# A change to a kernel

A Trainium2 kernel in raw Bass. Each change is traced through the code before it is run; then its result is given, and at the end why.

## The inputs

From the reference program:

~~~python
kernel_name = 'mk_hybrid_d1_jaxref_r8_972ff3'
~~~

The reference program's inputs, by name, type and shape:

~~~text
L0_attn_a_query: float32 [4, 512, 128]
L0_attn_a_W_qkv: float32 [384, 128]
L0_attn_a_b_qkv: float32 [384]
L0_attn_a_W_out: float32 [128, 128]
L0_attn_a_b_out: float32 [128]
L0_attn_a_weight_q: float32 [16, 3, 8]
L0_attn_a_weight_v: float32 [16, 3, 8]
L0_attn_b_Wq: float32 [128, 128]
L0_attn_b_bq: float32 [128]
L0_attn_b_Wk: float32 [128, 128]
L0_attn_b_bk: float32 [128]
L0_attn_b_Wv: float32 [128, 128]
L0_attn_b_bv: float32 [128]
L0_attn_b_Wo: float32 [128, 128]
L0_attn_b_bo: float32 [128]
L0_attn_b_Ws: float32 [16, 128]
L0_attn_b_bs: float32 [16]
L0_ffn_Wg: float32 [128, 8]
L0_ffn_W1: float32 [8, 128, 256]
L0_ffn_W2: float32 [8, 256, 128]
~~~

## The kernel

This version passes the check below. Parts that the changes do not touch are left out, as marked.

~~~python
from contextlib import ExitStack
import concourse.bass as bass
from concourse import mybir
F32 = mybir.dt.float32
F16 = mybir.dt.float16
BF16 = mybir.dt.bfloat16
ALU = mybir.AluOpType
ACT = mybir.ActivationFunctionType
AX_X = mybir.AxisListType.X
P = 128
B, L, D = 4, 512, 128
T = L // P
H, DH = 16, 8
GROUPS, HG = 4, 4
E, HID = 8, 256
HALVES = HID // P
# ... lines 17 to 23 stand in the diff
KG0, KS0 = L, L + N_GLOBAL
PAIR_KEYS, TOP_KEYS = slice(L, L + 2 * N_GLOBAL), slice(L + 2 * N_GLOBAL, L + 2 * N_GLOBAL + K_TOP)
SPREADS = HG + HG // 2
TAKEN = -3.0e38
OFF = -1.0e30
SHIFT = 24
LOCAL, GLOBAL, TOP = range(3)
BANDS = [(0, 16, 0), (16, 32, 1), (32, 64, 2), (64, 128, None)]
GPAIR = 2
UNITS_Q = HG * (T + 1) + HG // GPAIR
GLOBAL_W, TOP_W = HG * T, HG * T + HG // GPAIR
UNITS = HG * T + HG + HG // 2
ROWS = T + 2
# ... lines 37 to 39 left out
SCORE_RING = 3
PART = DH + 1
NG = B * GROUPS
# ... lines 43 to 45 left out
    def link(self, ins):
        self.n += 1
        ins.then_inc(self.sem, 1)
        self.eng.wait_ge(self.sem, self.n)
# ... lines 50 to 74 left out
def row_of(unit):
    g, u = divmod(unit, UNITS)
    return g * ROWS + min(u // HG, T + 1)
NORM_AT, KV_AT, AGAIN_AT = 9, 13, 20
# ... lines 79 to 85 stand in the diff
IN_RING, Y_RING = 8, 4
# ... lines 87 to 91 left out
        self.tag, self.first, self.count = tag, first, count
# ... lines 93 to 101 left out
LATE = Wave("late", 0, 3)
PAIRS = EARLY.first * E
NT_EARLY, NT = EARLY.nt, LATE.nt
# ... lines 105 to 108 left out
TABLE_PAIR = {11: (0, 1), 12: (2,)}
# ... lines 110 to 117 stand in the diff
NORMS_C = {(0, 4): 2, (0, 7): 3}
# ... lines 119 to 131 left out
ROUTES = {(8, 7): 0, (12, 7): 1, (14, 6): 2}
# ... lines 133 to 139 stand in the diff
    for a in range(2, B):
        step = n + 1 - A_PERIOD * (a - 2)
        if (a, step) != (2, 0) and 0 <= step < 7:
            yield step, a
def shared_bank_uses():
    order = [("qk", 0), ("qk", 1), ("kv", 0), ("again", 0)]
    for g in range(NG):
        at = {NORM_AT: ("norm", g - 1)} if g else {KV_ONE: ("kv", 1)}
        if g + 2 < NG:
            at[qk_at(g)], at[KV_AT] = ("qk", g + 2), ("kv", g + 2)
# ... lines 150 to 156 stand in the diff
            if (g, u) in ROUTES:
                at[u] = ("route", ROUTES[g, u])
# ... lines 159 to 171 left out
    middle, last = first + (TILES_BESIDE[m] + 1) // 2, first + TILES_BESIDE[m]
# ... lines 173 to 177 left out
def build(nc, x, w_qv, w_out, haar, haar_inv, chan, rows, w_gate, w1, w2, w_qkv, w_s, w_o,
          ident, band_q, band_k, tri, iota, tie, kshift, out):
    ctx = ExitStack()
    with ctx:
        def sb(name, shape, dt=F32):
            return ctx.enter_context(nc.sbuf_tensor(name, shape, dt))
# ... lines 184 to 186 left out
        WOUT = sb("WOUT", [P, D])
# ... lines 188 to 200 stand in the diff
        BANDK = sb("BANDK", [P, 2, P], BF16)
        POS = sb("POS", [P, T, P])
        BANDK32, TRI32 = (POS[:, 2 * n:2 * n + 2, :].rearrange("p t s -> p (t s)") for n in range(2))
        SUM2 = sb("SUM2", [P, T * HG, DH])
        IOTA32 = SUM2[:, :, :].rearrange("p n d -> p (n d)")
        IDB = sb("IDB", [P, P], BF16)
        IDH = sb("IDH", [P, P], F16)
        TRI = sb("TRI", [P, 2, P], BF16)
        IOTA = sb("IOTA", [P, P], BF16)
        TIE = sb("TIE", [P, E, E])
        KSH = sb("KSH", [P, 3])
        WPROD = sb("WPROD", [P, 3])
        BQV = sb("BQV", [P, 2])
        HALF = sb("HALF", [P, T])
        ZERO = sb("ZERO", [P, 1])
        MEAN_C = sb("MEAN_C", [P, 2, T])
        X = sb("X", [P, B * T, D])
        XNT_ALL = sb("XNT_ALL", [P, B * L])
        COMB = sb("COMB", [P, B * T, E])
        QKV = sb("QKV", [P, B * T, 3 * D])
# ... lines 221 to 227 left out
        HXT = sb("HXT", [P, L])
        QS = sb("QS", [P, L])
        VS = sb("VS", [P, L])
        PR = sb("PR", [P, L])
# ... lines 232 to 235 left out
        GP = sb("GP", [P, T, E])
# ... lines 237 to 253 stand in the diff
        KZ_LATER = [[sb(f"KZ{n}{i}", [P, L]) for i in range(HG)] for n in "BC"]
        KZ = [[r[:, :].bitcast(F16) for r in (QS, VS, PR, HXT)],
              *([r[:, :].bitcast(F16) for r in later] for later in KZ_LATER)]
        VSEL = [sb(f"VSEL{n}", [P, HG, SLOT]) for n in range(3)]
# ... lines 258 to 277 left out
        GW, GK, GS = (small[:, n * T * E:(n + 1) * T * E].rearrange("p (t e) -> p t e", t=T) for n in range(3))
# ... lines 279 to 295 stand in the diff
        XROW["early"] = early[:, 0:2 * EARLY.jt * ROW_W].rearrange("p (k j c) -> p k j c", k=2, j=EARLY.jt)
# ... lines 297 to 300 left out
        early = early[:, (2 + Y_RING) * P:]
# ... lines 302 to 307 stand in the diff
        UP_BANK, DOWN_BANK = BANK[0:2], BANK[2:4]
# ... lines 309 to 312 left out
        MISC = BANK[7]
# ... lines 314 to 328 stand in the diff
        S = {n: sem(n) for n in names}
        F = [{n: sem(f"ffn{f}_{n}") for n in ("up", "relu", "square", "square_act", "down", "acc")}
             for f in range(2)]
        R = {w.tag: {n: sem(f"{w.tag}_{n}") for n in
# ... lines 333 to 337 left out
        Y_OUT = {w.tag: [R[w.tag][f"y_out{n}"] for n in range(Y_RING)] for w in (EARLY, LATE)}
# ... lines 339 to 348 stand in the diff
        def free(*use):
            return USES[use]
        def seq(b):
            return slice(b * T, (b + 1) * T)
        def cols(b, t=None):
            return slice(b * L, (b + 1) * L) if t is None else slice(b * L + t * P, b * L + (t + 1) * P)
# ... lines 355 to 369 left out
        def norm_tile(n, b, t):
# ... lines 371 to 375 left out
                return XN[("c", "c", "g", "t")[b]][:, t, :]
# ... lines 377 to 384 stand in the diff
        @block.sync
        def _(sp):
            sp.dma_start(X[:, seq(0), :], x[:, seq(0), :]).then_inc(S["x0_in"], 16)
            sp.dma_start(X[:, seq(1), :], x[:, seq(1), :]).then_inc(S["x1_in"], 16)
# ... lines 389 to 391 left out
            for dst, src in ((ROW[:, :], rows), (WOUT[:, :], w_out),
                             (HINV[:, :], haar_inv), (IDENT[:, :], ident), (WG[:, :], w_gate),
                             (TIE[:, :, :], tie)):
                sp.dma_start(dst, src).then_inc(S["first_in"], 16)
            for b in range(2, B):
# ... lines 397 to 404 stand in the diff
# ... lines 405 to 416 left out
            def spread_top(g):
# ... lines 418 to 423 stand in the diff
# ... lines 424 to 445 left out
            sp.wait_ge(S["a_x1"], B)
            for n in range(NT_EARLY):
                if n % READ == 0:
                    read = tile_numbers(EARLY, n)
# ... lines 450 to 455 stand in the diff
            results(EARLY)
# ... lines 457 to 462 stand in the diff
                sp.wait_ge(S["misc_free"], free("kv", g) + 1)
                spread_top(g)
            sp.wait_ge(R["late"]["table"], 1)
            sp.wait_ge(R["late"]["scattered"], 16 * 2 * LATE.jt)
# ... lines 467 to 486 left out
        def _(pool):
            steps = Steps(pool, S["pool_step"])
# ... lines 489 to 504 left out
            def stacks(b):
                qst, kst = QST[b % 2], KST[b % 2]
                q, k = heads(QKV[:, seq(b), 0:D]), heads(QKV[:, seq(b), D:2 * D])
                if b >= 2:
                    pool.wait_ge(S["misc_full"], full("again", (b - 1) * GROUPS - 1))
                    nc.gpsimd.memset(qst[:, :, :, SHIFT:SHIFT + 3], 0.0)
# ... lines 511 to 530 stand in the diff
                pool.wait_ge(S["att_done"], g)
                link(nc.gpsimd.tensor_tensor(VG[64:128, b, :], VG[64:128, b, :], ROW[64:128, 3 * D:4 * D], ALU.add))
                nc.gpsimd.tensor_tensor(x, x, ROW[:, D:4 * D].unsqueeze(1).to_broadcast([P, T, 3 * D]), ALU.add).then_inc(S["c_bias"], 1)
            def global_values(b):
# ... lines 535 to 537 left out
                pair = vgz[:, :, :].rearrange("p (m two) c -> p m two c", two=2)
# ... lines 539 to 553 stand in the diff
                c = g % GROUPS * HG * DH
                o = AT[:, :, c:c + HG * DH].rearrange("p t (i d) -> p t i d", i=HG)
                two = SUM2[:, :, :].rearrange("p (t i) d -> p t i d", t=T)
                third = NRM[:, :, 2, :].rearrange("p (t i) d -> p t i d", t=T)
                nc.gpsimd.tensor_tensor(o, two, third, ALU.add).then_inc(S["att_done"], 1)
# ... lines 559 to 586 left out
# ... lines 587 to 593 stand in the diff
            nc.gpsimd.tensor_copy(IDB[:, :], IDENT[:, :])
            nc.gpsimd.tensor_copy(IDH[:, :], IDENT[:, :]).then_inc(S["consts_ready"], 1)
# ... lines 596 to 618 left out
# ... lines 619 to 634 stand in the diff
                        with_bias(a, 4).then_inc(S["t_xb"], 1)
                b = g // GROUPS
                for a in range(WAVE):
                    if (g, a) in ((6, 0), (10, 1), (13, 2)):
# ... lines 639 to 659 stand in the diff
            attended(NG - 1)
# ... lines 661 to 665 left out
        def _(act):
# ... lines 667 to 694 left out
            def c_turned(c):
# ... lines 696 to 698 left out
                else:
                    act.wait_ge(S["c_t"], c + 1)
                    nc.scalar.copy(XNT_ALL[:, cols(c)], turn_bank(c)[:, :]).then_inc(S["c_t_s"], 1)
            def scores_out(w):
                if w:
                    act.wait_ge(S["misc_full"], full("score"))
# ... lines 705 to 712 stand in the diff
                    nc.scalar.activation(ATT[:, :], MISC[:, :], ACT.Copy, scale=1.0 / 3.0).then_inc(S["misc_free"], 1)
                elif k == 2:
                    act.wait_ge(S["misc_full"], full("tail", b, 2))
# ... lines 716 to 801 left out
            def value_first_parts(b):
                if b >= 2:
                    act.wait_ge(S["pv_done"], (b - 1) * GROUPS * ROWS)
                elif b == 0:
# ... lines 806 to 812 stand in the diff
                last = zero(st[:].rearrange("p t h c -> p (t h c)").bitcast(F32))
            last.then_inc(S["act_zero1"], 1)
# ... lines 815 to 884 left out
            for g in range(NG):
                b = g // GROUPS + 1
                for u in range(UNITS):
# ... lines 888 to 899 left out
# ... lines 900 to 906 stand in the diff
                    kind, *which = C_AT.get((g, u - 1), ("none",))
# ... lines 908 to 938 left out
        def _(dve):
# ... lines 940 to 1016 left out
            def table(w, part):
# ... lines 1018 to 1035 left out
                else:
                    link(nc.vector.tensor_tensor(ts, tile, ts, ALU.subtract))
# ... lines 1038 to 1049 stand in the diff
            def row_numbers(w):
# ... lines 1051 to 1106 left out
            def tail(b, k):
# ... lines 1108 to 1116 left out
                elif k == 3:
                    dve.wait_ge(S["misc_full"], full("tail", b, 3))
                    gate_differences(MISC[:, 0:T * E].rearrange("p (t e) -> p t e", t=T), S["misc_free"])
# ... lines 1120 to 1154 stand in the diff
                qst, h = QST[g // GROUPS % 2], g % GROUPS * HG + i
                dve.wait_ge(S["p1_done"], v + 1)
                if t < T:
                    lo, hi = key_range(t)
# ... lines 1159 to 1182 left out
            def maxima(units):
                for v in units:
                    g, w = divmod(v, UNITS_Q)
                    maximum(g, w)
# ... lines 1187 to 1256 left out
            for i in range(NT_EARLY):
# ... lines 1258 to 1294 stand in the diff
                        row_numbers(LATE)
                    if (g, u) in SLOTS_AT:
# ... lines 1297 to 1299 left out
                        dve.wait_ge(S["misc_free"], free("route", a) + 1)
                        places_of_rows(LATE, a)
                    if (g, u) in TABLE_STEPS:
# ... lines 1303 to 1312 stand in the diff
                        tail(NORMS[g, u], 2)
# ... lines 1314 to 1320 stand in the diff
# ... lines 1321 to 1353 left out
        def _(pe):
# ... lines 1355 to 1495 left out
            def keep_busy(bank, n):
                zeros = W12[:, E, :].bitcast(F16)
                for _ in range(n):
                    mm(bank[:, :], zeros[:, 0:P], zeros[:, 0:L], start=True, stop=True)
            def transpose_again(g):
# ... lines 1501 to 1523 stand in the diff
                if v >= SCORE_RING:
                    pe.wait_ge(S["max_done"], v - SCORE_RING + 1)
                bank = P1_BANK[v % SCORE_RING]
                q, k = QT1[g % 2], KZ[g % 3][i]
                if t < T:
                    if w == 0:
                        pe.wait_ge(S["misc_free"], free("qk", g) + 1)
                        pe.wait_ge(KEYS_IN[g % 2], spread_done(g))
                    lo, hi = key_range(t)
                    last = mm(bank[:, 0:(hi - lo) * P], q[:, t * P:(t + 1) * P], k[:, lo * P:hi * P], start=True, stop=True)
                elif t == T:
                    if i == 0:
                        pe.wait_ge(TOP_KEYS_IN[g % 2], top_spread_done(g))
                    for s in range(T):
                        last = mm(bank[:, s * K_TOP:(s + 1) * K_TOP], q[:, s * P:(s + 1) * P], k[:, TOP_KEYS], start=True, stop=True)
                else:
                    for s in range(T):
                        last = mm(bank[:, s * GPAIR * N_GLOBAL:(s + 1) * GPAIR * N_GLOBAL], q[:, s * P:(s + 1) * P], k[:, PAIR_KEYS],
                                  start=True, stop=True)
                last.then_inc(S["p1_done"], 1)
# ... lines 1544 to 1564 left out
            def pv(g, r):
# ... lines 1566 to 1571 stand in the diff
                for n in range(HG):
                    h = g % GROUPS * HG + n
                    out_n = OUT_BANK[32 * n:32 * n + 32, :]
                    if r < T:
                        pt = PT[(u + n) % PT_RING]
                        lo, hi = key_range(r)
# ... lines 1578 to 1586 left out
            def norm(g):
# ... lines 1588 to 1591 left out
                last.then_inc(S["misc_full"], 1)
            def sel_scores(w):
# ... lines 1594 to 1611 stand in the diff
# ... lines 1612 to 1624 left out
            keep_busy(UP_BANK[1], 2)
# ... lines 1626 to 1632 stand in the diff
                b, e = divmod(n, E)
# ... lines 1634 to 1685 left out
            pe.wait_ge(R["early"]["tile_y"], NT_EARLY)
            pe.wait_ge(S["c_stored"], 2 * (T + 1))
# ... lines 1688 to 1706 stand in the diff
# ... lines 1707 to 1710 left out
            for g in range(NG):
                for u in range(UNITS):
# ... lines 1713 to 1722 left out
# ... lines 1723 to 1729 stand in the diff
                    elif kind == "score":
                        sel_scores(1)
# ... lines 1732 to 1740 stand in the diff
                        a = ROUTES[g, u]
# ... lines 1742 to 1752 stand in the diff
# ... lines 1753 to 1777 left out
                    pe.wait_ge(R["late"]["tile_y"], NT)
# ... lines 1779 to 1800 left out
    chan = np.zeros((P, 10), f32)
# ... lines 1802 to 1807 left out
    w_s = np.zeros((D, SLOT), f32)
# ... lines 1809 to 1817 left out
    band_q = np.concatenate([np.where(j < i, OFF, 0), 0 * i, np.where(j > i, OFF, 0)], 1).astype(f32)
# ... lines 1819 to 1822 left out
    kshift = np.zeros((P, 3), f32)
# ... lines 1824 to 1845 left out
~~~

## The check

Each version is built for the chip and then run in the instruction-level simulator with its race detector on. The run must end, and the outputs must be finite and agree with the reference within bounds. A version can fail by a data race, a semaphore race, a deadlock, NaN or inf, wrong values, a read of memory that it has not written, or a refusal by the build. The simulator fills memory that was never written with NaN and refuses most reads of bytes that still belong to an earlier tile.

## Change 1, to the kernel above

~~~diff
--- before.py
+++ after.py
@@ -17,7 +17,12 @@
 N_GLOBAL = 64
 K_TOP = L // 4
 ROUNDS = K_TOP // 8
+PICKS = 3 * ROUNDS - 1
+REST = 16 * (11 + P // H)
+LH = L // 2
 SLOT = 32
+K_W = SLOT // 2
+KV_W = K_W + DH
 LN_EPS = 1e-5
 SCALE = float(1.0 / (DH ** 0.5))
 KW = L + N_GLOBAL + K_TOP
@@ -79,7 +84,7 @@
 KV_ONE = 2
 PAIR = 2
 ROWS_SEL = PAIR * SLOT
-MORE_ROUNDS = {(g, u) for g in range(1, 5) for u in (1, 4, 7, 11, 12, 17, 20)} | {(5, u) for u in (1, 2, 3, 5)}
+MORE_ROUNDS = {(g, u) for g in range(1, 5) for u in range(0, UNITS, 2)} | {(5, u) for u in (0, 2, 4)}
 A_PERIOD = 3
 LANE_BEFORE = {2: 0, 3: 2}
 GATE_SPREAD = ((0, 1, 2, 3, 4, 5),)
@@ -110,8 +115,8 @@
 C_PAIR = 8
 ZERO_PAIR = {2: (1, 0), 3: (1, 1), 4: (1, 2), 5: (1, 3), 6: (0, 0), 7: (0, 1), 8: (0, 2), 9: (0, 3)}
 C_TILE, SCORES_TILE, QKV_TILE, QK_TILE, VALUE_TILE = 2, 3, 7, {5: 0, 6: 1}, 4
-ROUNDS_TILE = {i: 1 + (i + 1) % 2 if i < 13 else 2 for i in range(4, NT_EARLY - 1)}
-VALUES_TILE = {7: (0, 1), 11: (2,), 15: (3,)}
+ROUNDS_TILE = {i: 2 if i < 12 else 3 for i in range(4, NT_EARLY - 1)}
+ROWS_TILE, STORE_TILE = 7, 12
 C_AT = {(0, 11): ("turn", 2), (0, 16): ("turn", 3), (0, 18): ("score",),
         (1, 6): ("qkv", 2, 0), (1, 17): ("qkv", 2, 1), (2, 6): ("qkv", 2, 2), (2, 17): ("qkv", 2, 3),
         (3, 6): ("qkv", 3, 0), (3, 17): ("qkv", 3, 1), (4, 6): ("qkv", 3, 2), (6, 7): ("qkv", 3, 3)}
@@ -133,7 +138,7 @@
 SLOTS_AT = {(8, 8): 0, (12, 8): 1, (14, 7): 2}
 TABLE_STEPS = {(14, 11): 0, (14, 14): 1, (14, 17): 2}
 SCATTERS = {9: (0, range(0, 4)), 10: (0, range(4, 8)), 13: (1, range(0, 8)), 14: (2, range(0, 8))}
-SEL_GROUP, SEL_AT, POS_AT = 5, 7, 11
+SEL_GROUP, SEL_AT = 5, 7
 def a_steps(n):
     if n < 2:
         yield 5 + n, 1
@@ -150,7 +155,7 @@
         if g + 1 < NG:
             at[AGAIN_AT] = ("again", g + 1)
         if g == SEL_GROUP:
-            at[SEL_AT], at[POS_AT] = ("sel",), ("pos",)
+            at[SEL_AT] = ("sel",)
         for u in range(UNITS):
             if (g, u) in TAILS:
                 at[u] = ("tail", *TAILS[g, u])
@@ -188,13 +193,15 @@
         HAAR = sb("HAAR", [P, P])
         HINV = sb("HINV", [P, P])
         CHAN = sb("CHAN", [P, 10])
+        BS = sb("BS", [P, 2])
+        PLACE = sb("PLACE", [P, B * H])
         ROW = sb("ROW", [P, 5 * D])
         WG = sb("WG", [P, E])
         W12 = sb("W12", [P, E + 1, HID + HALVES * D])
         W1 = W12[:, 0:E, 0:HID]
         W2 = W12[:, 0:E, HID:].rearrange("p e (h d) -> p e h d", h=HALVES)
         WQKV = sb("WQKV", [P, 3 * D])
-        WS = sb("WS", [P, SLOT])
+        WS = sb("WS", [P, SLOT + H])
         WO = sb("WO", [P, D])
         IDENT = sb("IDENT", [P, P])
         BANDQ = sb("BANDQ", [P, 3 * P])
@@ -237,17 +244,23 @@
         GT = sb("GT", [P, T, E, E])
         GQ = sb("GQ", [P, T, E, E])
         GR = sb("GR", [P, T, E])
-        SC = sb("SC", [P, L])
-        SW = sb("SW", [P, L])
-        M8 = sb("M8", [P, 8])
-        SEL = sb("SEL", [P, T, P], BF16)
+        SC = sb("SC", [P, LH])
+        SW = sb("SW", [P, LH])
+        BEST = sb("BEST", [P, 2, K_TOP])
+        FOUND = sb("FOUND", [P, K_TOP], mybir.dt.uint32)
+        TSEB = sb("TSEB", [P, 2, K_TOP])
+        HALF_B = sb("HALF_B", [P, 2, PAIR, H])
+        FIRST_HALF = sb("FIRST_HALF", [P, PAIR, H])
+        TOKEN = sb("TOKEN", [P, PAIR, H])
+        CHOSEN = sb("CHOSEN", [P, B * H], mybir.dt.uint32)
         QST = [sb(f"QST{n}", [P, T, H, SLOT], F16) for n in range(2)]
         KST = [sb(f"KST{n}", [P, T, H, SLOT], F16) for n in range(2)]
         V32 = [sb(f"V32{n}", [P, T, H, SLOT]) for n in range(2)]
-        VR = sb("VR", [P, T, H, DH])
-        V3 = [sb(f"V3{n}", [P, T, H, 3, DH], BF16) for n in range(2)]
+        KV = sb("KV", [P, T, H, KV_W])
+        GOT = [sb(f"GOT{n}", [P, HG, KV_W]) for n in range(2)]
+        GOT_K = [sb(f"GOT_K{n}", [P, HG, K_W]) for n in range(2)]
         VGZ = [sb(f"VGZ{n}", [P, H, SLOT]) for n in range(2)]
-        OH = [sb(f"OH{n}", [P, HG, T, P], BF16) for n in range(2)]
+        ROOM = [sb(f"ROOM{n}", [P, 2 * L]) for n in range(2)]
         QT1 = [sb(f"QT1{n}", [P, L], F16) for n in range(2)]
         QT2 = [sb(f"QT2{n}", [P, L], F16) for n in range(2)]
         KALL = [sb(f"KALL{n}", [P, KW], F16) for n in range(2)]
@@ -279,17 +292,16 @@
         NTE, FIRST, LAST, COUNT = (small[:, P + n * E:P + (n + 1) * E] for n in range(4))
         TE, TS = (small[:, 2 * P + n * NT:2 * P + (n + 1) * NT] for n in range(2))
         QKV_A, QKV_B = (QKV[:, lo:hi, :].rearrange("p n c -> p (n c)") for lo, hi in ((0, LATE.jt), (LATE.jt, B * T)))
-        OH_FREE = [oh[:].rearrange("p h t q -> p (h t q)").bitcast(F32) for oh in OH]
         XROW = {"late": QKV_A[:, 0:2 * LATE.jt * ROW_W].rearrange("p (k j c) -> p k j c", k=2, j=LATE.jt)}
         QKV_A = QKV_A[:, 2 * LATE.jt * ROW_W:]
         YST = {"late": [QKV_A[:, n * D:(n + 1) * D] for n in range(Y_RING)]}
         XTS = {"late": [QKV_B[:, IN_RING * ROW_W + n * P:IN_RING * ROW_W + (n + 1) * P] for n in range(2)]}
         TR = {"late": [QKV_A[:, Y_RING * P + n * HID:Y_RING * P + (n + 1) * HID] for n in range(2)]}
         XT_IN = {"late": [QKV_B[:, n * ROW_W:(n + 1) * ROW_W] for n in range(IN_RING)]}
-        TH = {"late": [OH_FREE[0][:, n * HID:(n + 1) * HID] for n in range(2)]}
+        TH = {"late": [ROOM[0][:, n * HID:(n + 1) * HID] for n in range(2)]}
         WST = {"late": [*KZ_LATER[0], *KZ_LATER[1]]}
         YB = {"late": [[r.rearrange("p (t d) -> p t d", t=T) for r in pair]
-                       for pair in ((QS[:, :], VS[:, :]), (PR[:, :], HXT[:, :]), (OH_FREE[1][:, 0:L], OH_FREE[1][:, L:2 * L]))]}
+                       for pair in ((QS[:, :], VS[:, :]), (PR[:, :], HXT[:, :]), (ROOM[1][:, 0:L], ROOM[1][:, L:2 * L]))]}
         early = QKV[:, EARLY.first * T:B * T, :].rearrange("p n c -> p (n c)")
         YB["early"] = [[early[:, n * L:(n + 1) * L].rearrange("p (t d) -> p t d", t=T) for n in (2 * b, 2 * b + 1)]
                        for b in range(EARLY.count)]
@@ -302,6 +314,7 @@
         TR["early"], TH["early"] = ([early[:, n * HID:(n + 1) * HID] for n in (k, k + 1)] for k in (0, 2))
         WST["early"] = [OS, AT[:, :, :].rearrange("p t d -> p (t d)"),
                         *(xb[:, :, :].rearrange("p t d -> p (t d)") for xb in XB), *RELU]
+        KV_ROWS = [nc.dram_tensor(f"kv_rows{b}", [L * H, KV_W], F32) for b in range(B)]
         XS = {w.tag: nc.dram_tensor("xs_" + w.tag, [w.slots, ROW_W], F32) for w in (EARLY, LATE)}
         YT = {w.tag: nc.dram_tensor("yt_" + w.tag, [2 * w.jt * P, D], F32) for w in (EARLY, LATE)}
         BANK = [ctx.enter_context(nc.psum_tensor(f"BANK{n}", [P, 512], F32)) for n in range(8)]
@@ -314,15 +327,15 @@
         T_BANK = {"early": BANK[0], "late": BANK[4]}
         U_BANK = {"early": BANK[1:3], "late": BANK[5:7]}
         D_BANK = {"early": BANK[3:5], "late": BANK[3:4]}
-        PLACE_BANK, IDLE_BANK = BANK[1], BANK[2]
+        IDLE_BANK = BANK[2]
         CHAIN_BANK = [BANK[4:7], (BANK[2], BANK[3], BANK[7])]
         MISC16 = MISC[:, :].bitcast(F16)
         names = """x0_in haar_in first_in x1_in x_in rest_in bias_ready consts_ready
             a_mv a_rstd a_xn a_haar a_haar_s a_qv a_q_s a_prod a_coef a_coef_s a_back a_xb a_x1
             g_mv g_rstd g_xn g_t g_t_s g_logit g_sub g_exp g_comb
             c_mv c_rstd c_xn c_t c_t_s c_qkv c_stored c_bias
-            sel_score sel_score_s sel_mask sel_t sel_t_s sel_pos sel_done
-            zero_ready act_zero0 act_zero1 act_zero2 heads_zero keys_in0 keys_in1 top_keys_in0 top_keys_in1 stack stack_hi value_hi stack_v onehot onehot_dve p1_done max_done
+            sel_score sel_score_s sel_found sel_t sel_done
+            zero_ready act_zero0 act_zero1 act_zero2 heads_zero keys_in0 keys_in1 top_keys_in0 top_keys_in1 stack stack_hi value_hi stack_v kv_ready kv_stored got0 got1 got_k p1_done max_done
             misc_full misc_free p2_done exp_done pv_done out_s att_done
             route x_sum
             t_xb t_mv t_rstd t_xn t_exp t_comb stored dve_step pool_step""".split()
@@ -339,10 +352,13 @@
         Y_IN = {w.tag: [R[w.tag][f"y_in{b}"] for b in range(w.count)] for w in (EARLY, LATE)}
         KEYS_IN = [S["keys_in0"], S["keys_in1"]]
         TOP_KEYS_IN = [S["top_keys_in0"], S["top_keys_in1"]]
+        GOT_IN = [S["got0"], S["got1"]]
         USES = shared_bank_uses()
         def spread_done(g):
             return 16 * SPREADS * (g // 2 + 1)
         def top_spread_done(g):
+            return 16 * HG * (g // 2 + 1)
+        def got_done(g):
             return 16 * HG * (g // 2 + 1)
         def full(*use):
             return USES[use] + 1
@@ -377,8 +393,6 @@
             return XROW["late"][:, 0, b * T + t, 0:D] if b < WAVE else XN["t"][:, t, :]
         def score_bank(w):
             return MISC
-        def sel_columns(w):
-            return slice(w * ROWS_SEL, (w + 1) * ROWS_SEL)
         def heads(x):
             return x.rearrange("p t (h d) -> p t h d", h=H)
         block = ctx.enter_context(nc.Block())
@@ -397,8 +411,9 @@
                 sp.dma_start(X[:, seq(b), :], x[:, seq(b), :]).then_inc(S["x_in"], 16)
             for dst, src in ((W1, w1), (W2, w2), (WQKV[:, :], w_qkv),
                              (BANDK32[:, :], band_k), (TRI32[:, :], tri), (IOTA32[:, :], iota),
-                             (WS[:, :], w_s), (WO[:, :], w_o), (BANDQ[:, :], band_q),
-                             (KSH[:, :], kshift)):
+                             (WS[:, 0:SLOT], w_s), (WO[:, :], w_o), (BANDQ[:, :], band_q),
+                             (KSH[:, :], kshift), (WS[:, SLOT:SLOT + H], w_s[:, 0:H]),
+                             *((BS[r:r + H, :], chan[r // SLOT * SLOT:r // SLOT * SLOT + H, 8:10]) for r in range(0, P, H))):
                 sp.dma_start(dst, src).then_inc(S["rest_in"], 16)
             sp.wait_ge(S["act_zero1"], 1)
             for w, reps in ((EARLY, 20), (LATE, 36)):
@@ -418,6 +433,10 @@
                 for i in range(HG):
                     r = slice(32 * i, 32 * i + 32)
                     sp.dma_start(KZ[g % 3][i][r, TOP_KEYS], KALL[g % 2][r, KS0:KW]).then_inc(TOP_KEYS_IN[g % 2], 16)
+            def store_rows(b):
+                sp.wait_ge(S["kv_ready"], b + 1)
+                rows_b = KV_ROWS[b][:, :].rearrange("(t p h) c -> p t (h c)", t=T, p=P)
+                sp.dma_start(rows_b, KV[:, :, :, :].rearrange("p t h c -> p t (h c)")).then_inc(S["kv_stored"], 16)
             def tile_numbers(w, n):
                 _, read = nc.values_load_multi_w_load_instructions(
                     TABLE[0:1, n:min(n + READ, w.nt)], engines=[mybir.EngineType.SP], min_val=0, max_val=E * w.jt,
@@ -450,6 +469,8 @@
                 if n == HG:
                     sp.wait_ge(F[0]["square_act"], PAIRS)
                 tile_load(EARLY, n, read[n % READ])
+                if n == STORE_TILE:
+                    store_rows(0)
             sp.wait_ge(S["misc_free"], free("qk", 0) + 1)
             sp.wait_ge(S["heads_zero"], 3)
             spread(0)
@@ -457,6 +478,8 @@
             sp.wait_ge(S["misc_free"], free("qk", 1) + 1)
             spread(1)
             for g in range(NG):
+                if g % GROUPS == GROUPS - 1 and g // GROUPS + 1 < B:
+                    store_rows(g // GROUPS + 1)
                 if g >= 2:
                     sp.wait_ge(S["misc_free"], free("qk", g) + 1)
                     spread(g)
@@ -511,20 +534,11 @@
                 pool.wait_ge(S["stack_hi"], b + 1)
                 nc.gpsimd.tensor_tensor(qst[:, :, :, 2 * DH:3 * DH], q, qst[:, :, :, 0:DH], ALU.subtract)
                 nc.gpsimd.tensor_tensor(kst[:, :, :, DH:2 * DH], k, kst[:, :, :, 0:DH], ALU.subtract).then_inc(S["stack"], 1)
-            def value_part(b, part):
-                v3 = V3[b % 2]
-                v = heads(QKV[:, seq(b), 2 * D:3 * D])
-                if part == 0:
-                    pool.wait_ge(S["value_hi"], b + 1)
-                elif part == 1:
-                    link(nc.gpsimd.tensor_tensor(VR[:, :, :, :], v, v3[:, :, :, 0, :], ALU.subtract))
-                elif part == 2:
-                    link(nc.gpsimd.tensor_copy(v3[:, :, :, 1, :], VR[:, :, :, :]))
-                else:
-                    nc.gpsimd.tensor_tensor(v3[:, :, :, 2, :], VR[:, :, :, :], v3[:, :, :, 1, :], ALU.subtract)
-            def values(b):
-                for part in range(4):
-                    value_part(b, part)
+            def key_rows(b):
+                pool.wait_ge(S["stack"], b + 1)
+                pool.wait_ge(S["value_hi"], b + 1)
+                kst = KST[b % 2][:].rearrange("p t h c -> p (t h c)").bitcast(F32).rearrange("p (n c) -> p n c", c=K_W)
+                nc.gpsimd.tensor_copy(KV[:, :, :, 0:K_W].rearrange("p t h c -> p (t h) c"), kst).then_inc(S["kv_ready"], 1)
             def qkv_bias(b, g):
                 pool.wait_ge(S["misc_free"], free("qkv", b, T - 1) + 1)
                 x = QKV[:, seq(b), :]
@@ -539,15 +553,24 @@
                 link(nc.gpsimd.tensor_copy(pair[0:64, :, 0, 2 * PART:2 * PART + DH], even))
                 nc.gpsimd.tensor_copy(pair[64:128, :, 1, 2 * PART:2 * PART + DH], odd).then_inc(S["stack_v"], 1)
                 pool.wait_ge(S["stack_v"], b + 1)
-            def onehot(g, parts=range(HG)):
-                if g >= 2 and 0 in parts:
+            def gather(g):
+                if g % GROUPS == 0:
+                    pool.wait_ge(S["kv_stored"], 16 * (g // GROUPS + 1))
+                if g >= 2:
+                    pool.wait_ge(S["got_k"], g - 1)
+                for i in range(HG):
+                    c = g * HG + i
+                    nc.gpsimd.indirect_dma_start(
+                        GOT[g % 2][:, i, :], None, KV_ROWS[g // GROUPS][:, :], bass.IndirectOffsetOnAxis(ap=CHOSEN[:, c:c + 1], axis=0),
+                        bounds_check=L * H - 1, oob_is_err=False).then_inc(GOT_IN[g % 2], 16)
+            def gathered(g):
+                pool.wait_ge(GOT_IN[g % 2], got_done(g))
+                if g >= 3:
+                    pool.wait_ge(S["pv_done"], (g - 3) * ROWS + T + 1)
+                if g >= 2:
                     pool.wait_ge(S["misc_full"], full("kv", g - 2))
-                for i in parts:
-                    c = g // GROUPS * SLOT + g % GROUPS * HG + i
-                    for t in range(T):
-                        last = nc.gpsimd.tensor_scalar(OH[g % 2][:, i, t, :], IOTA[:, :], POS[:, t, c:c + 1], None, ALU.is_equal)
-                if HG - 1 in parts:
-                    last.then_inc(S["onehot"], 1)
+                nc.gpsimd.tensor_copy(VSEL[g % 3][:, :, PART:PART + DH], GOT[g % 2][:, :, K_W:K_W + DH])
+                nc.gpsimd.tensor_copy(GOT_K[g % 2][:, :, :], GOT[g % 2][:, :, 0:K_W]).then_inc(S["got_k"], 1)
             def attended(g):
                 pool.wait_ge(S["misc_free"], free("norm", g) + 1)
                 link(nc.gpsimd.tensor_tensor(SUM2[:, :, :], NRM[:, :, 0, :], NRM[:, :, 1, :], ALU.add))
@@ -587,7 +610,7 @@
             rstd("a", 2)
             rstd("g", 0)
             rstd("g", 1)
-            pool.wait_ge(S["rest_in"], 160)
+            pool.wait_ge(S["rest_in"], REST)
             nc.gpsimd.tensor_copy(BANDK[:, :, :], BANDK32[:, :].rearrange("p (s i) -> p s i", s=2))
             nc.gpsimd.tensor_copy(TRI[:, :, :], TRI32[:, :].rearrange("p (s i) -> p s i", s=2))
             nc.gpsimd.tensor_copy(IOTA[:, :], IOTA32[:, :])
@@ -619,16 +642,19 @@
             rstd("c", 1)
             for n in range(NT_EARLY):
                 tile_out(EARLY, n)
-                for part in VALUES_TILE.get(n, ()):
-                    value_part(0, part)
+                if n == ROWS_TILE:
+                    key_rows(0)
             for slot in range(Y_RING):
                 pool.wait_ge(Y_OUT["early"][slot], 16 * slot_count(EARLY, slot))
             global_values(0)
-            pool.wait_ge(S["onehot_dve"], 1)
-            onehot(1)
+            pool.wait_ge(S["sel_done"], 1)
+            gather(0)
+            gather(1)
             rstd("c", 2)
             rstd("c", 3)
-            onehot(2)
+            gathered(0)
+            gathered(1)
+            gather(2)
             for g in range(NG):
                 if g == 1:
                     for a in range(2):
@@ -639,21 +665,22 @@
                         rstd("t", a)
                 if g % GROUPS == 2 and b and b + 1 < B:
                     with_bias(b + 1, 4).then_inc(S["t_xb"], 1)
-                if g in (SEL_GROUP, NG - GROUPS):
+                if g + 2 < NG:
+                    gathered(g + 2)
+                if g:
                     attended(g - 1)
                 if g == SEL_GROUP:
-                    pool.wait_ge(S["misc_free"], free("pos") + 1)
-                if g + 3 < NG:
-                    onehot(g + 3)
-                if g and g not in (SEL_GROUP, NG - GROUPS):
-                    attended(g - 1)
+                    pool.wait_ge(S["sel_done"], 2)
+                if g + 3 < NG and (g + 3) % GROUPS:
+                    gather(g + 3)
                 if g in BIAS_C:
                     qkv_bias(BIAS_C[g], g)
                 if g % GROUPS == 0 and b + 1 < B:
                     stacks(b + 1)
-                if g % GROUPS == 1 and b + 1 < B:
-                    values(b + 1)
+                    key_rows(b + 1)
                     global_values(b + 1)
+                if g + 3 < NG and (g + 3) % GROUPS == 0:
+                    gather(g + 3)
                 if g in SCATTERS:
                     for n in SCATTERS[g][1]:
                         scatter(LATE, SCATTERS[g][0], n)
@@ -705,8 +732,8 @@
                     act.wait_ge(S["sel_t"], w)
                 else:
                     act.wait_ge(S["sel_score"], 1)
-                nc.scalar.activation(SC[0:ROWS_SEL, :], MISC[0:ROWS_SEL, :], ACT.Identity,
-                                     bias=CHAN[0:ROWS_SEL, 8:9]).then_inc(S["misc_free" if w else "sel_score_s"], 1)
+                nc.scalar.activation(SC[0:ROWS_SEL, 0:LH], MISC[0:ROWS_SEL, 0:LH], ACT.Identity,
+                                     bias=BS[0:ROWS_SEL, 0:1]).then_inc(S["misc_free" if w else "sel_score_s"], 1)
             def tail(b, k):
                 if k == 0:
                     act.wait_ge(S["misc_full"], full("tail", b, 0))
@@ -806,7 +833,9 @@
                     act.wait_ge(S["c_stored"], T + 1)
                 v = heads(QKV[:, seq(b), 2 * D:3 * D])
                 nc.scalar.copy(V32[b % 2][:, :, :, 0:DH], v)
-                nc.scalar.copy(V3[b % 2][:, :, :, 0, :], v).then_inc(S["value_hi"], 1)
+                if b:
+                    act.wait_ge(S["kv_stored"], 16 * b)
+                nc.scalar.copy(KV[:, :, :, K_W:K_W + DH], v).then_inc(S["value_hi"], 1)
             act.wait_ge(S["zero_ready"], 1)
             zero(W12[:, E, :]).then_inc(S["act_zero0"], 1)
             for st in (*QST, *KST):
@@ -900,7 +929,6 @@
                     if u == 8 and b < B:
                         if g % GROUPS == 0:
                             stack_first_parts(b)
-                        elif g % GROUPS == 1:
                             value_first_parts(b)
                     if (g, u - 1) in TAILS:
                         tail(*TAILS[g, u - 1])
@@ -1038,12 +1066,14 @@
                     link(nc.vector.scalar_tensor_tensor(out=ts, in0=te, scalar=float(w.jt), in1=ts, op0=ALU.mult, op1=ALU.add))
                     nc.vector.tensor_scalar(TABLE[:, 0:w.nt], ts, float(E * w.jt), None, ALU.min).then_inc(R[w.tag]["table"], 1)
             def routing_constants():
-                dve.wait_ge(S["rest_in"], 160)
+                dve.wait_ge(S["rest_in"], REST)
                 scratch = GT[:, :, :, :].rearrange("p t e f -> p (t e f)")[:, 0:P]
                 for w in (EARLY, LATE):
                     nc.vector.tensor_scalar(EBASE[w.tag][:, :], IOTA32[:, 0:E], float(w.region), -float(w.region + 1), ALU.mult, ALU.add)
                 nc.vector.tensor_scalar(K128[:, :], IOTA32[:, 0:LATE.jt], float(P), -float(P), ALU.mult, ALU.add)
                 nc.vector.tensor_scalar(TILEI[:, :], IOTA32[:, 0:NT], -1.0, None, ALU.add)
+                for b in range(B):
+                    nc.vector.tensor_scalar(PLACE[:, b * H:(b + 1) * H], IOTA32[:, 0:H], float(LH * H - 1), None, ALU.add)
                 link(nc.vector.tensor_tensor(scratch, IDENT[:, :], IOTA32[:, :], ALU.mult))
                 link(nc.vector.reduce_sum(PIDX[:, :], scratch, AX_X))
                 link(nc.vector.tensor_scalar(PIDX[:, :], PIDX[:, :], -float(P + 1 + UNUSED), None, ALU.add))
@@ -1120,35 +1150,50 @@
                 elif k == 4:
                     gate("t", b)
             taken = [0, 0]
-            def rounds(w, halves):
-                sc, sw, m8 = SC[0:ROWS_SEL, :], SW[0:ROWS_SEL, :], M8[0:ROWS_SEL, :]
-                for n in range(taken[w], taken[w] + halves):
+            def picks(w, count):
+                sc, sw = SC[0:ROWS_SEL, 0:LH], SW[0:ROWS_SEL, 0:LH]
+                for n in range(taken[w], min(taken[w] + count, PICKS)):
+                    k, step = divmod(n, 3)
                     if n == 0 and w:
                         dve.wait_ge(S["misc_free"], free("score") + 1)
                     elif n == 0:
                         dve.wait_ge(S["sel_score_s"], 1)
-                    src = sc if n < 2 else sw
-                    if n % 2 == 0:
-                        link(nc.vector.max(m8, src))
+                    src = sw if k else sc
+                    best, found = BEST[0:ROWS_SEL, 0, 8 * k:8 * k + 8], FOUND[0:ROWS_SEL, 8 * k:8 * k + 8]
+                    if step == 0:
+                        link(nc.vector.max(best, src))
+                    elif step == 1:
+                        link(nc.vector.max_index(found, best, src))
                     else:
-                        link(nc.vector.match_replace(out=sw, in_to_replace=m8, in_values=src, imm_value=TAKEN))
-                taken[w] += halves
-            def mask(w):
-                assert taken[w] == 2 * ROUNDS
-                nc.vector.tensor_scalar(SC[0:ROWS_SEL, :], SW[0:ROWS_SEL, :], TAKEN, None, ALU.is_equal).then_inc(S["sel_mask"], 1)
-            def marks(bank):
-                return nc.vector.tensor_copy(SEL[:, :, 0:ROWS_SEL], bank[:, 0:T * ROWS_SEL].rearrange("p (t s) -> p t s", t=T))
-            def places(w, bank):
-                return nc.vector.tensor_tensor(POS[:, :, sel_columns(w)], bank[:, 0:T * ROWS_SEL].rearrange("p (t s) -> p t s", t=T),
-                                               SEL[:, :, 0:ROWS_SEL], ALU.mult)
-            def gathered_kv(g):
+                        link(nc.vector.match_replace(out=sw, in_to_replace=best, in_values=src, imm_value=TAKEN))
+                taken[w] = min(taken[w] + count, PICKS)
+            def both_orders(w):
+                assert taken[w] == PICKS
+                best, tseb = BEST[0:ROWS_SEL, :, :], TSEB[0:ROWS_SEL, :, :]
+                link(nc.vector.tensor_copy(best[:, 1, :], FOUND[0:ROWS_SEL, :]))
+                nc.vector.tensor_copy(tseb, best[:, :, ::-1]).then_inc(S["sel_found"], 1)
+            def row_choice(w, bank, freed):
+                view = bank[:, 0:4 * ROWS_SEL].rearrange("p (n s f h) -> p n s f h", n=4, s=PAIR, f=2)
+                places = slice(PAIR * w * H, PAIR * (w + 1) * H)
+                link(nc.vector.tensor_copy(HALF_B[:, :, :, :], view[:, 2:4, :, 1, :]))
+                nc.vector.tensor_tensor(FIRST_HALF[:, :, :], view[:, 0, :, 0, :], HALF_B[:, 0, :, :], ALU.is_ge)
+                last = nc.vector.tensor_tensor(TOKEN[:, :, :], view[:, 1, :, 0, :], HALF_B[:, 1, :, :], ALU.subtract)
+                if freed:
+                    last.then_inc(S["misc_free"], 1)
+                    dve.wait_ge(S["misc_free"], free("sel") + 1)
+                else:
+                    link(last)
+                link(nc.vector.scalar_tensor_tensor(out=TOKEN[:, :, :], in0=TOKEN[:, :, :], scalar=-float(LH), in1=FIRST_HALF[:, :, :],
+                                                    op0=ALU.add, op1=ALU.mult))
+                link(nc.vector.tensor_tensor(TOKEN[:, :, :], TOKEN[:, :, :], HALF_B[:, 1, :, :], ALU.add))
+                nc.vector.scalar_tensor_tensor(out=CHOSEN[:, places], in0=TOKEN[:, :, :].rearrange("p s h -> p (s h)"), scalar=float(H),
+                                               in1=PLACE[:, places], op0=ALU.mult, op1=ALU.add).then_inc(S["sel_done"], 1)
+            def chosen_keys(g):
                 dve.wait_ge(S["misc_full"], full("kv", g))
                 if g >= 2:
                     dve.wait_ge(TOP_KEYS_IN[g % 2], top_spread_done(g - 2))
-                nc.vector.tensor_scalar(KALL[g % 2][:, KS0:KW], MISC[:, 0:K_TOP], KSH[:, TOP:TOP + 1], None, ALU.add)
-                nc.vector.reduce_sum(VSEL[g % 3][:, :, PART:PART + DH],
-                                     MISC[:, K_TOP:K_TOP + HG * 3 * DH].rearrange("p (i s d) -> p i d s", i=HG, s=3),
-                                     AX_X).then_inc(S["misc_free"], 1)
+                nc.vector.tensor_scalar(KALL[g % 2][:, KS0:KW], MISC16[:, 0:K_TOP], KSH[:, TOP:TOP + 1], None,
+                                        ALU.add).then_inc(S["misc_free"], 1)
             def maximum(g, w):
                 i, t = q_unit(g, w)
                 v = g * UNITS_Q + w
@@ -1258,37 +1303,30 @@
                 early_id(i)
                 if QKV_TILE <= i < QKV_TILE + T + 1:
                     c_add(1, i - QKV_TILE)
-                rounds(0, ROUNDS_TILE.get(i, 0))
-            rounds(0, 2 * ROUNDS - taken[0])
-            mask(0)
+                picks(0, ROUNDS_TILE.get(i, 0))
+            picks(0, PICKS)
+            both_orders(0)
             maxima(range(0, 3))
             dve.wait_ge(S["sel_t"], 1)
-            marks(BANK[0]).then_inc(S["sel_t_s"], 1)
+            row_choice(0, BANK[0], False)
             maxima(range(3, 7))
-            dve.wait_ge(S["sel_pos"], 1)
-            places(0, PLACE_BANK).then_inc(S["sel_done"], 1)
-            dve.wait_ge(S["sel_done"], 1)
-            for i in range(HG):
-                for t in range(T):
-                    last = nc.vector.tensor_scalar(OH[0][:, i, t, :], IOTA[:, :], POS[:, t, i:i + 1], None, ALU.is_equal)
-            last.then_inc(S["onehot_dve"], 1)
-            maxima(range(7, 10))
-            gathered_kv(0)
             for a in range(EARLY.first, B):
                 add_experts(EARLY, a)
                 dve.wait_ge(S["x_sum"], a - EARLY.first + 1)
                 stats("c", a)
-            maxima(range(10, UNITS_Q))
+            maxima(range(7, 14))
+            chosen_keys(0)
+            maxima(range(14, UNITS_Q))
             maxima(range(UNITS_Q, UNITS_Q + FIRST_LEAD))
             for g in range(NG):
                 for u in range(UNITS):
                     maxima(scored_beside(g, u))
                     if (g, u) in MORE_ROUNDS:
-                        rounds(1, 1)
-                        if taken[1] == 2 * ROUNDS:
-                            mask(1)
+                        picks(1, 1)
+                        if taken[1] == PICKS:
+                            both_orders(1)
                     if g == 0 and u == KV_ONE + 1:
-                        gathered_kv(1)
+                        chosen_keys(1)
                     if (g, u) == (7, 1):
                         dve.wait_ge(S["stack"], WAVE)
                         dve.wait_ge(S["stack_v"], WAVE)
@@ -1303,10 +1341,7 @@
                         table(LATE, TABLE_STEPS[g, u])
                     if (g, u) == (SEL_GROUP, SEL_AT + 1):
                         dve.wait_ge(S["misc_full"], full("sel"))
-                        marks(MISC).then_inc(S["misc_free"], 1)
-                    if (g, u) == (SEL_GROUP, POS_AT + 1):
-                        dve.wait_ge(S["misc_full"], full("pos"))
-                        places(1, MISC).then_inc(S["misc_free"], 1)
+                        row_choice(1, MISC, True)
                     if (g, u) in GATES:
                         gate_part("t", *GATES[g, u])
                     if (g, u) in NORMS:
@@ -1314,7 +1349,7 @@
                     if u == NORM_AT + 1 and g:
                         divide(g - 1)
                     if u == KV_AT + 1 and g + 2 < NG:
-                        gathered_kv(g + 2)
+                        chosen_keys(g + 2)
                     if (g, u - 1) in TAILS:
                         a, k = TAILS[g, u - 1]
                         if k != 2:
@@ -1501,23 +1536,11 @@
                 pe.wait_ge(S["max_done"], (g + 1) * UNITS_Q)
                 pe.wait_ge(S["misc_free"], free("again", g))
                 transpose_stack(MISC16[:, 0:L], QST[g // GROUPS % 2], g).then_inc(S["misc_full"], 1)
-            def gather_kv(g):
-                pe.wait_ge(S["stack_v"], g // GROUPS + 1)
-                if g == 0:
-                    pe.wait_ge(S["onehot_dve"], 1)
-                else:
-                    pe.wait_ge(S["onehot"], g)
+            def turn_keys(g):
+                pe.wait_ge(S["got_k"], g + 1)
                 pe.wait_ge(S["misc_free"], free("kv", g))
-                par, c = g // GROUPS % 2, g % GROUPS * HG
-                for t in range(T):
-                    for i in range(HG):
-                        mm(MISC[32 * i:32 * i + 32, 0:K_TOP], KST[par][:, t, c + i, :], OH[g % 2][:, i, t, :],
-                           start=(t == 0), stop=(t == T - 1))
-                for i in range(HG):
-                    for t in range(T):
-                        last = mm(MISC[:, K_TOP + i * 24:K_TOP + (i + 1) * 24], OH[g % 2][:, i, t, :],
-                                  V3[par][:, t, c + i, :, :].rearrange("p s d -> p (s d)"), start=(t == 0), stop=(t == T - 1))
-                last.then_inc(S["misc_full"], 1)
+                chosen = GOT_K[g % 2][:, :, :].rearrange("p h c -> p (h c)").bitcast(F16)
+                nc.tensor.transpose(MISC16[:, 0:K_TOP], chosen, IDH[:, :]).then_inc(S["misc_full"], 1)
             def p1(g, w):
                 i, t = q_unit(g, w)
                 v = g * UNITS_Q + w
@@ -1566,6 +1589,8 @@
                 count = HG // 2 if r == T + 1 else HG
                 u = g * UNITS + r * HG
                 pe.wait_ge(S["exp_done"], u + count)
+                if r == T:
+                    pe.wait_ge(S["got_k"], g + 1)
                 if r == 0 and g:
                     pe.wait_ge(S["out_s"], g)
                 par = g // GROUPS % 2
@@ -1594,18 +1619,16 @@
                 if w:
                     pe.wait_ge(S["misc_free"], free("score"))
                 for s in range(PAIR):
-                    last = mm(MISC[SLOT * s:SLOT * (s + 1), :], WS[:, :], XNT_ALL[:, cols(PAIR * w + s)], start=True, stop=True)
+                    x0 = (PAIR * w + s) * L
+                    for f in range(2):
+                        last = mm(MISC[SLOT * s:SLOT * (s + 1), 0:LH], WS[:, f * H:f * H + SLOT], XNT_ALL[:, x0 + f * LH:x0 + (f + 1) * LH],
+                                  start=(f == 0), stop=(f == 1))
                 last.then_inc(S["misc_full" if w else "sel_score"], 1)
-            def sel_marks(bank):
-                for t in range(T):
-                    last = nc.tensor.transpose(bank[:, t * ROWS_SEL:(t + 1) * ROWS_SEL], SC[0:ROWS_SEL, t * P:(t + 1) * P],
-                                               IDENT[0:ROWS_SEL, 0:ROWS_SEL])
-                return last
-            def sel_places(bank):
-                for t in range(T):
-                    for s in range(t + 1):
-                        last = mm(bank[:, t * ROWS_SEL:(t + 1) * ROWS_SEL], TRI[:, 0 if s == t else 1, :], SEL[:, s, 0:ROWS_SEL],
-                                  start=(s == 0), stop=(s == t))
+            def turn_orders(bank):
+                for n, rows_n in enumerate((BEST, TSEB)):
+                    for k in range(2):
+                        lo = (2 * n + k) * ROWS_SEL
+                        last = nc.tensor.transpose(bank[:, lo:lo + ROWS_SEL], rows_n[0:ROWS_SEL, k, :], IDENT[0:ROWS_SEL, 0:ROWS_SEL])
                 return last
             pe.wait_ge(S["act_zero0"], 1)
             keep_busy(UP_BANK[1], 9)
@@ -1626,7 +1649,7 @@
             a_step(5, 0)
             keep_busy(UP_BANK[1], 2)
             a_step(6, 0)
-            pe.wait_ge(S["rest_in"], 160)
+            pe.wait_ge(S["rest_in"], REST)
             s = F[0]
             up(s, 0, 0, 0)
             for n in range(PAIRS):
@@ -1688,19 +1711,15 @@
             for w in range(0, 3):
                 p1(0, w)
             keep_busy(IDLE_BANK, 6)
-            pe.wait_ge(S["sel_mask"], 1)
-            sel_marks(BANK[0]).then_inc(S["sel_t"], 1)
-            for w in range(3, 7):
+            pe.wait_ge(S["sel_found"], 1)
+            turn_orders(BANK[0]).then_inc(S["sel_t"], 1)
+            for w in range(3, 14):
                 p1(0, w)
-            keep_busy(IDLE_BANK, 2)
-            pe.wait_ge(S["sel_t_s"], 1)
-            sel_places(PLACE_BANK).then_inc(S["sel_pos"], 1)
-            for w in range(7, 10):
-                p1(0, w)
-            keep_busy(IDLE_BANK, 10)
-            gather_kv(0)
-            keep_busy(IDLE_BANK, 8)
-            for w in range(10, UNITS_Q):
+                keep_busy(IDLE_BANK, 1)
+            keep_busy(IDLE_BANK, 4)
+            turn_keys(0)
+            keep_busy(IDLE_BANK, 4)
+            for w in range(14, UNITS_Q):
                 p1(0, w)
                 keep_busy(IDLE_BANK, 1)
             keep_busy(IDLE_BANK, 4)
@@ -1723,7 +1742,7 @@
                     if u == qk_at(g) and g + 2 < NG:
                         transpose_qk(g + 2)
                     if g == 0 and u == KV_ONE:
-                        gather_kv(1)
+                        turn_keys(1)
                     kind, *which = C_AT.get((g, u), ("none",))
                     if kind == "turn":
                         c_turn(*which)
@@ -1732,9 +1751,9 @@
                     elif kind == "qkv":
                         c_qkv(*which)
                     if (g, u) == (SEL_GROUP, SEL_AT):
-                        pe.wait_ge(S["sel_mask"], 2)
+                        pe.wait_ge(S["sel_found"], 2)
                         pe.wait_ge(S["misc_free"], free("sel"))
-                        sel_marks(MISC).then_inc(S["misc_full"], 1)
+                        turn_orders(MISC).then_inc(S["misc_full"], 1)
                     if u == NORM_AT and g:
                         norm(g - 1)
                     if (g, u) in ROUTES:
@@ -1742,11 +1761,8 @@
                         pe.wait_ge(R["late"]["mask"], a + 1)
                         pe.wait_ge(S["misc_free"], free("route", a))
                         route(LATE, a, MISC).then_inc(S["misc_full"], 1)
-                    if (g, u) == (SEL_GROUP, POS_AT):
-                        pe.wait_ge(S["misc_free"], free("pos"))
-                        sel_places(MISC).then_inc(S["misc_full"], 1)
                     if u == KV_AT and g + 2 < NG:
-                        gather_kv(g + 2)
+                        turn_keys(g + 2)
                     if (g, u) in TAILS:
                         tail(*TAILS[g, u])
                     if u == AGAIN_AT and g + 1 < NG:
~~~

### Trace

1. Inventory, in diff order.
   - Constants: `PICKS = 47`, `REST = 304`, `LH = 256`, `K_W = 16`, `KV_W = 24`; new `MORE_ROUNDS`, `ROUNDS_TILE`, `ROWS_TILE`, `STORE_TILE`. The "pos" use of MISC goes.
   - Buffers: BS, PLACE, a wider WS, BEST, FOUND, TSEB, HALF_B, FIRST_HALF, TOKEN, CHOSEN, KV, GOT, GOT_K, ROOM and DRAM KV_ROWS are new. M8, SEL, VR, V3 and OH go; SC and SW are halved.
   - Semaphores: sel_found, kv_ready, kv_stored, got0/1 and got_k replace sel_mask, sel_t_s, sel_pos, onehot and onehot_dve.
   - SP: extra rest loads, `store_rows`. Pool: `key_rows`, `gather`, `gathered`. ACT: bias from BS, V copied into KV, value parts moved to g%4==0. DVE: `picks`, `both_orders`, `row_choice`, `chosen_keys`. PE: `turn_keys`, `turn_orders`, split scores, p1 reordering.

2. Space. Added per partition: 8+256+64+1024+512+1024+256+128+128+256+6144+768+512+8192 = 19272 B. Removed: 2048+32+1024+2048+6144+8192 = 19488 B. The net is 216 B less, so it fits.

3. rest_in. The list has W1, W2, WQKV, BANDK32, TRI32, IOTA32, WS, WO, BANDQ, KSH = 10, one more WS, and 8 BS pieces: 19 × 16 = 304 = REST. Pool, DVE and PE wait for REST. ACT first reads BS after `sel_score`, which PE raises after its own REST wait. Closed.

4. Scores. `WS[:, f*H:f*H+SLOT]`: f=0 takes columns 0:32, f=1 takes 16:48, which is columns 16:32 of w_s (started as zeros; the fill is left out) followed by w_s[:,0:16]. Rows 0-15 get the first half of the tokens, rows 16-31 the second, accumulated with start on f=0 only. The s=1 output lies in the next quadrant, so the Trainium skill's PSUM page (first_mm clears bank × quadrant) leaves the two slots independent. BS for r=16 takes chan[0:16], the right bias.

5. Picks. n=0 max of SC, n=1 max_index, n=2 match_replace to SW; n=45, 46 are max and max_index of round 15. All are linked. Is the second wave complete? UNITS=22, so 4×11+3 = 47 = PICKS, ending at (5,4), where `both_orders(1)` passes its assert. PE waits `sel_found` 2 at (5,7). May w=1 overwrite BEST while PE transposes it? DVE waited `sel_t` 1 before leaving the prelude. Closed.

6. Choice. Best 128 of each half, one descending and one reversed: the larger of A[k] and B[127-k] over k is exactly the top 128 of the union. `turn_orders` fills 4×64 = 256 fp32 columns of one bank, matching `(n s f h)` = 4·2·2·16. Each tensor_tensor has at most one PSUM input. Index: first half gives (a−256)·16 + h + 4096 = 16a+h; otherwise 16(b+256)+h. PLACE is iota(1-based)+4095 = h+4096. KV_ROWS is `(t p h)`, row 16·token+h. Column c = g·4+i equals 16·batch+head. Correct, and at most 8191.

7. KV bytes. KST slots of 32 fp16 are 16 fp32 words; a finite fp16 in the upper half cannot form an fp32 NaN exponent, so a Pool fp32 copy is safe. V goes to columns 16:24. `turn_keys` transposes [128, 128] fp16 with IDH into MISC16, giving row 32i+slot, column key: the layout that the old one-hot matmul produced.

8. Does the removed BANK[0] wait (`sel_t_s`) leave a hole? p1(0,3..6) already ran beside the old read of BANK[0], and 7..13 use the same three-bank ring. Other PE writes beyond IDLE_BANK come after `turn_keys(0)`, which waits got_k 1, itself after Pool's `sel_done` 1, raised after DVE's read. Units below 14 are under GLOBAL_W = 16, so none should need the top keys (q_unit is left out). Closed.

9. Removed `stack_v` wait in PE. got_k is raised by Pool after `global_values(0)`; for b+1, `global_values` runs at g=4b and `gathered(4b+4)` at g=4b+2. `turn_keys` waits got_k g+1, so VGZ is ordered. V32 is ordered through `key_rows`, which waits value_hi.

10. KV reuse. ACT for b waits `kv_stored` 16b; Pool's key part waits value_hi b+1, hence follows the same store. The store waits kv_ready, which follows both writers. ACT's KST overwrite for b+2 follows its own wait for store b, made in value_first_parts(b+1). Only one store is in flight, so kv_stored has one meaning.

11. GOT and VSEL. `gather(g)` waits got_k g−1. `gathered(g)` waits 64·(g//2+1) on its own parity semaphore, and no second group of that parity is in flight: gather(4) is issued at g=1 after gathered(2). VSEL reuse waits pv_done (g−3)·6+5, GOT_K reuse waits full("kv", g−2). PE waits got_k at r==T. The initial fill of VSEL is left out, so its order against Pool's first write cannot be read.

12. Deadlock at the prelude? DVE: row_choice(0), maxima 3-6, add_experts and stats c, maxima 7-13, chosen_keys(0). Pool: sel_done, gather 0 and 1, rstd c 2 and 3, gathered(0). Stats precede chosen_keys, so rstd does not wait on it. The producer of x_sum is left out.
    SP at tile 12 waits kv_ready 1, made at Pool tile 7, whose tiles were already loaded. `key_rows(0)` needs stack 1, whose Pool call is left out, but QK_TILE 5 suggests that it comes earlier.

13. Deadlock in the loop? gather(4) on Pool g=1 waits kv_stored 32; SP reaches store_rows(1) after spread_top(2), from PE (0,13), which needs got_k 3 from Pool g=0. Middle: gather(8) on g=5 needs SP g=7, after kv 6 at PE (4,13), got_k 7 from Pool g=4; sel_done 2 comes at DVE (5,8), with gathered(7) already issued for PE (5,13). Last: gather(12) on g=9 needs store_rows(3) at SP g=11, fed at ACT (8,8). ACT (4,8) waits pv_done 24, rows of g 0-3, whose exps ACT has already done. No cycle.

14. Late buffers: ROOM is 1024 words, used for TH [0:512] and YB [0:1024], with no alias. `QKV_A` reuse at (7,1) waits stack_v 3, after value_hi 3. Closed.

15. Weighing: no fault is found. The riskiest access is Pool's write to VSEL and GOT_K while PE may read earlier groups, closed by the `pv_done` and `full("kv", g - 2)` waits. Residual risk lies in the `::-1` operand, the VSEL fill and the left-out ACT and x_sum order. The forecast is that the check passes.

Verdict before the run: it passes the check (chance of passing: 75 in 100).

### Result

The version failed with a data race.

~~~text
RaceCondition: Serialization hazard (Pool instruction with Q7 core 4 reading SBUF partitions 64-79 then Pool instruction with Q7 core 0 reading SBUF partitions 64-79): the earlier instruction completes at semaphore $159 >= 128 and engine Pool has only waited for $159 >= 64 when the current instruction issues; two Q7 cores both reading, or both writing, the same 16 SBUF partitions at the same time can corrupt data and hang the Pool engine (seen on trn2 hardware). Make the Pool engine wait for the earlier instruction's completion before it issues the current one.
Earlier instruction:
I-1594 :  PL DMACopy out=[dt.float32@GOT1_set+72:[[96, 128], [1, 24]]] in=[dt.float32@kv_rows0_set:[[24, 8192], [1, 24]], dt.uint32@CHOSEN_set+15:[[64, 128], [1, 1]], R[Pool_val_8191_1592]] queue=qPoolDynamic mode=Copy oob_is_err=False cce_op=AluOpType.bypass single_packet=False ant_dge_precooked=False  update:S[got1]+=16
Current instruction:
I-1603 :  PL TensorCopy wait:S[pool_step]>=23 out=[dt.float32@VGZ1_set+32818:[[512, 64], [64, 8], [1, 8]]] in=[dt.float32@VG_set+32904:[[512, 64], [16, 8], [1, 8]]]  update:S[stack_v]++1
~~~

## Trying a fix

The earlier instruction is the fourth indirect DMA of `gather(3)`: `CHOSEN` column 15, target `GOT1`, complete at 128 on `got1`. Its core 4 reads partitions 64-79. The current one is the odd-head copy of `global_values(1)`, which starts at partition 64, so its core 0 reads 64-79. Pool has waited only for 64, in `gathered(1)`. In iteration 0 the added `if g + 3 < NG and (g + 3) % GROUPS:` issues `gather(3)` ahead of `global_values(1)`; the wait for 128 is in `gathered(3)`, an iteration later. Later batches repeat this, and `qkv_bias` starts its `VG[64:128, ...]` add at 64 after the same gather. One repair is to leave no gather in flight there. Since `gathered(g + 2)` drains earlier ones, issuing every `gather(g + 3)` after both calls suffices and needs no new wait.

~~~diff
--- before.py
+++ after.py
@@ -672,6 +672,4 @@
                 if g == SEL_GROUP:
                     pool.wait_ge(S["sel_done"], 2)
-                if g + 3 < NG and (g + 3) % GROUPS:
-                    gather(g + 3)
                 if g in BIAS_C:
                     qkv_bias(BIAS_C[g], g)
@@ -680,5 +678,5 @@
                     key_rows(b + 1)
                     global_values(b + 1)
-                if g + 3 < NG and (g + 3) % GROUPS == 0:
+                if g + 3 < NG:
                     gather(g + 3)
                 if g in SCATTERS:
~~~

Before each partition-64 access in the loop, `gathered(g + 2)` has waited for every issued gather. `global_values` and `qkv_bias` also wait for their own such access before a new gather starts. Each moved gather is consumed only by the next iteration's `gathered`, already behind those calls, so no wait cycle is added; counts and space stay unchanged. Left-out Pool accesses and a second fault hidden by this one remain the risks, but passing is more likely. Chance of passing: 77 in 100.

The patched version passed the check.

The run confirms that without a gather in flight at the partition-64 accesses the check passes; the patched version was not run on a chip. It cures the fault by order alone and gives up the overlap of `gather(3)`, `gather(7)` and `gather(11)` with `stacks`, `key_rows` and `global_values`. `BIAS_C` is left out, so which trips exposed `qkv_bias` is a guess, and no run tested that part alone. The gather in flight there would be that trip's own `gather(g + 3)`, which need not be `gather(3)`.

## Why change 1 failed

The deciding rule comes from the message: two Q7 cores must not both read, or both write, the same 16 SBUF partitions at once. The hazard is real on trn2, so a chip is exposed. The Trainium skill's GPSIMD page adds that consecutive Pool instructions are no barrier between cores.

Before the change `onehot` was Pool compute over all partitions and left no DMA in flight, and `global_values` stood ahead of the scatters in its trip.

The trace in hindsight. Steps 9 and 11 passed over the place. Step 9 used `global_values` only to order VGZ for PE, and step 11 judged `gather` by GOT, VSEL and semaphore counts. Both assumed that a Pool DMA in flight matters only to those who touch its data. No step asked which Q7 cores read `CHOSEN[:, c:c + 1]`, or which Pool compute instruction starts at another partition before `pool.wait_ge(GOT_IN[g % 2], got_done(g))`.

The same order stood at g = 4 and g = 8, though the failing run stopped at the first. The patched version moves those gathers too.

Step 15's choice of VSEL and GOT_K as the riskiest access was therefore wrong. The space sum, the 47 picks, the REST count and the gather and store counts hold on recounting.

To carry over. When a Pool instruction, such as an indirect DMA, is added or moved, list the Pool instructions that can be in flight together with it, with no wait on the earlier one's completion between them. Check whether their operands start at different partitions, such as 0 and 64, so that two different Q7 cores both read, or both write, the same 16 partitions.
